# Transformer block with windowed, full and linear attention, MLP and routed experts

A Trainium2 kernel in raw Bass, and a series of changes to it. Each change is traced through the code, then its result is given.

The kernel handles eight batches as four pairs, and each pair runs through stream `A` (windowed attention, linear attention, MLP) and one pair later through stream `F` (full attention and router logits). Each stream owns four PSUM banks in `c.ps`; the tensor engine writes them, and ScalarE and VectorE take turns at reading them. After the pairs, VectorE computes the routing with help from the tensor engine and ScalarE, and four trips over two experts each read token rows, run two matmul layers with a Gelu and store the results. A gather then fetches the expert rows, and VectorE combines them into the output. Named semaphores order the engines: `need` waits for a count within trip `i`, and `need_last` waits for all trips before `i`.

## The inputs

The reference program's inputs, by name, type and shape:

~~~text
x: float32 [8, 3, 128, 128]
txt: float32 [8, 128, 192]
L0_tok_W: float32 [192, 768]
L0_tok_b: float32 [192]
L0_attn_ln1_g: float32 [192]
L0_attn_ln1_b: float32 [192]
L0_attn_attn_qkv_w: float32 [192, 576]
L0_attn_attn_qkv_b: float32 [576]
L0_attn_attn_proj_w: float32 [192, 192]
L0_attn_attn_proj_b: float32 [192]
L0_attn_ssm_qkv_w: float32 [192, 576]
L0_attn_ssm_qkv_b: float32 [576]
L0_attn_ssm_out_w: float32 [192, 192]
L0_attn_ssm_out_b: float32 [192]
L0_attn_ssm_ln_g: float32 [192]
L0_attn_ssm_ln_b: float32 [192]
L0_attn_out_w: float32 [192, 192]
L0_attn_out_b: float32 [192]
L0_attn_mlp_w1: float32 [192, 768]
L0_attn_mlp_b1: float32 [768]
L0_attn_mlp_w2: float32 [768, 192]
L0_attn_mlp_b2: float32 [192]
L0_attn_lnm_g: float32 [192]
L0_attn_lnm_b: float32 [192]
L0_ffn_ln1_w: float32 [192]
L0_ffn_ln1_b: float32 [192]
L0_ffn_ln2_w: float32 [192]
L0_ffn_ln2_b: float32 [192]
L0_ffn_attn_qkv_w: float32 [192, 576]
L0_ffn_attn_qkv_b: float32 [576]
L0_ffn_attn_proj_w: float32 [192, 192]
L0_ffn_attn_proj_b: float32 [192]
L0_ffn_w_g: float32 [192, 8]
L0_ffn_exp_fc_w: float32 [8, 192, 768]
L0_ffn_exp_fc_b: float32 [8, 1, 768]
L0_ffn_exp_proj_w: float32 [8, 768, 192]
L0_ffn_exp_proj_b: float32 [8, 1, 192]
~~~

## The kernel

This version passes the check below. Parts that the changes do not touch are left out, as marked.

~~~python
from contextlib import ExitStack
import concourse.bass as bass
from concourse import mybir
ALU = mybir.AluOpType
ACT = mybir.ActivationFunctionType
F32 = mybir.dt.float32
BF16 = mybir.dt.bfloat16
I32 = mybir.dt.int32
AX = mybir.AxisListType.X
P = 128
D = 192
HALF = 96
HEADS, HD = 12, 16
GROUPS, GH = 3, 4
BATCH, IMG, TXT = 8, 64, 128
SEQ = IMG + TXT
PAIRS, TILES = BATCH // 2, 3
COLS = 2 * SEQ
TOKENS = BATCH * SEQ
KT = 768 // P
HID = 4 * D
MT = HID // P
WINDOW = 64
EXPERTS = 8
CAP = 2 * 5 * TOKENS // (4 * EXPERTS)
CAP += CAP % 2
SLOT_TILES = 4
SLOTS = CAP // SLOT_TILES
EPS = 1e-5
SCALE = HD ** -0.5
ELU_EPS = 1e-4
DUMP = EXPERTS * CAP
ROWS = DUMP + 2 * TOKENS
W_FULL = SEQ + TXT + TXT
W_WIN = 2 * IMG + TXT + TXT
assert SLOTS <= P and CAP <= 512
class Named(dict):
    def __getattr__(self, name):
        return self[name]
TILE_AT = (P, 0, 2 * P)
IMG_COLS = (slice(TXT, SEQ), slice(SEQ, SEQ + IMG))
TXT_COLS = (slice(0, TXT), slice(SEQ + IMG, COLS))
def tile_cols(ap, t):
    return ap[:, TILE_AT[t]:TILE_AT[t] + P]
def seen_by_image(ap, s, kind, at=0):
    if kind == "full":
        return ap[:, s * SEQ - at:(s + 1) * SEQ - at]
    if s == 1:
        return ap[:, SEQ - at:SEQ + 2 * IMG - at]
    return ap[:, 0:2 * TXT].rearrange("p (a b) -> p a b", a=2)[:, :, 0:IMG]
def build(nc, d, out):
    ctx = ExitStack()
    with ctx:
        def sb(name, shape, dt=F32):
            return ctx.enter_context(nc.sbuf_tensor(name, shape, dt))
        SEM, PER = {}, {}
        def sem(name, per=1):
            SEM[name] = ctx.enter_context(nc.semaphore(name))
            PER[name] = per
            return SEM[name]
        def need(eng, name, i, k=None):
            eng.wait_ge(SEM[name], i * PER[name] + (PER[name] if k is None else k))
        def need_last(eng, name, i):
            if isinstance(i, int) and i == 0:
                return
            eng.wait_ge(SEM[name], i * PER[name])
        def apart(eng):
            eng.wait_ge(SEM["setup_pool"], FILLS)
        identf = sb("identf", [P, P])
        identb = sb("identb", [P, P], BF16)
# ... lines 71 to 89 left out
        w_g = sb("w_g", [HALF, 2, EXPERTS])
        affine = sb("affine", [HALF, 5, 2, 2])
        LN1, LNS, LNM, LNF1, LNF2 = range(5)
        def cut(buf, at, a, b):
            return buf[:, at:at + a * b].rearrange("p (a b) -> p a b", a=a)
        def stream(n):
            c = Named(n=n)
            c.ps = ctx.enter_context(nc.psum_tensor(f"ps_{n}", [P, 4, 512], F32))
            c.work = sb(f"work_{n}", [P, 2 * GROUPS * COLS + GH * W_FULL])
            c.qT = cut(c.work, 0, GROUPS, COLS)
            c.kT = cut(c.work, GROUPS * COLS, GROUPS, COLS)
            c.PT = cut(c.work, 2 * GROUPS * COLS, GH, W_FULL)
            for name, shape in (("V", [P, TILES, HEADS, 32]),
                                ("negm", [P, TILES, P]), ("rec", [P, COLS]), ("OT", [P, GROUPS, COLS]),
                                ("xln", [P, TILES, D]), ("xhat", [P, TILES, D]),
                                ("xnT", [HALF + 1, 2, COLS])):
                c[name] = sb(f"{name}_{n}", shape)
            return c
        A, F = stream("a"), stream("f")
        A.kind, F.kind = "win", "full"
        A.w, F.w = "attn", "ffn"
        hA = sb("hA", [P, TILES, D])
        hF = sb("hF", [P, TILES, D])
        xT_in = sb("xT_in", [P, KT, P])
        e_ssm = sb("e_ssm", [P, 2, COLS])
        r_ssm = sb("r_ssm", [P, COLS])
        aoT = sb("aoT", [HALF, 2, COLS])
        uT = sb("uT", [HALF + 1, 2, COLS])
        sohat = sb("sohat", [P, TILES, D])
        x2 = sb("x2", [P, TILES, D])
        hs = sb("hs", [P, TILES, D])
        g_work = sb("g_work", [P, MT * COLS])
        gT = cut(g_work, 0, MT, COLS)
        x1 = sb("x1", [P, TILES, D])
        hx_all = sb("hx_all", [P, PAIRS, TILES, D])
        xh_all = sb("xh_all", [P, PAIRS, TILES, D])
        logits = sb("logits", [P, PAIRS, TILES, EXPERTS])
        def ln(name, src, dst):
            L = Named(name=name, src=src, dst=dst)
            L.st = sb(f"{name}_st", [P, TILES, 6])
            L.mv = sb(f"{name}_mv", [P, TILES, 2])
            L.ve = sb(f"{name}_ve", [P, TILES])
            L.rs = sb(f"{name}_rs", [P, TILES])
            for s, per in (("stats", TILES), ("aggr", TILES), ("var", 1), ("rstd", 1), ("out", TILES)):
                sem(f"{name}_{s}", per)
            return L
# ... lines 136 to 158 left out
        FILLS = 15
        ready = sem("setup_pool")
        loads = ["const", "tok", "attn", "ssm", "mlp", "ffn"]
        LOADED = {n: 0 for n in loads}
        for n in loads:
            sem("ld_" + n)
        xb_dram = nc.dram_tensor("xb_rows", [ROWS, D], F32, kind="Internal").ap()
        ob_dram = nc.dram_tensor("ob_rows", [EXPERTS * CAP, D], F32, kind="Internal").ap()
        zrow = g_work[:, 0:EXPERTS * CAP // P * D // 10]
        R = Named()
        NT = PAIRS * TILES
        for name, shape, dt in (("m", [P, 2, NT], F32), ("eq", [P, NT, EXPERTS], F32),
                                ("cand", [P, NT, EXPERTS], F32), ("mc", [P, NT], F32),
                                ("first", [P, 2, NT, EXPERTS], F32), ("l2", [P, NT, EXPERTS], F32),
                                ("fb", [P, PAIRS, TILES, 2, EXPERTS], BF16), ("dm", [P, NT], F32), ("ex", [P, NT], F32),
                                ("den", [P, NT], F32), ("p", [P, 2, NT], F32),
# ... lines 175 to 177 left out
                                ("kept", [P, PAIRS, TILES, 2, EXPERTS], F32),
                                ("slotv", [P, PAIRS, TILES, 2, EXPERTS], F32),
                                ("ks", [P, PAIRS, TILES, 2], F32), ("slot", [P, PAIRS, TILES, 2], F32),
                                ("dumpv", [P, PAIRS, TILES, 2], F32),
                                ("wgt", [P, PAIRS, TILES, 2], F32),
                                ("gidx", [P, PAIRS, TILES, 2], I32), ("sidx", [P, PAIRS, TILES, 2], I32)):
            R[name] = sb("r_" + name, shape, dt)
        desc = sb("desc", [P, EXPERTS])
        ebase = sb("ebase", [P, EXPERTS])
        dump_id = sb("dump_id", [P, PAIRS, TILES, 2])
        w_fc = [sb("w_fc0", [HALF + 1, 2, HID]), w_m1]
        w_pj = [w_m2, w_tok]
        b_pj = [sb(f"b_pj{j}", [P, D]) for j in range(2)]
# ... lines 191 to 212 left out
        f_steps = ([("ln0", 0), ("ln1", 0), ("xT", 0), ("qkv", 0)]
                   + [(s, g) for g in range(GROUPS) for s in ("S", "M", "ST", "PV")]
                   + [("fproj", 0), ("ln2", 0), ("x2T", 0), ("logit", 0)])
        def steps(parts, ia, jf):
            na = len(a_steps) if ia is not None else 0
            nf = len(f_steps) if jf is not None else 0
            turns = sorted([((k + 0.5) / na, 0, k) for k in range(na)] + [((k + 0.5) / nf, 1, k) for k in range(nf)])
            for _, which, k in turns:
                name, g = (a_steps, f_steps)[which][k]
                part = parts.get(("af"[which], name))
                if part:
                    part((ia, jf)[which], g)
        def all_pairs(eng, parts):
            steps(parts, 0, None)
            steps(parts, 1, 0)
            with eng.Fori(1, PAIRS - 1) as j:
                steps(parts, j + 1, j)
            steps(parts, None, PAIRS - 1)
        block = ctx.enter_context(nc.Block())
        def stored(n, j):
            return sum(16 * (2 if m % TILES == 0 else 1) for m in range(n) if m % 2 == j)
        @block.sync
        def _(sp):
            def load(n, dst, src):
                LOADED[n] += 16
                sp.dma_start(dst, src).then_inc(SEM["ld_" + n], 16)
            def a_in(i):
                need_last(sp, "h0_ps", i)
                sp.dma_start(xT_in[:], d.xT[i]).then_inc(SEM["x_in"], 16)
                need_last(sp, "hs", i)
                need_last(sp, "a0_out", i)
                sp.dma_start(hA[:, 1:3, :], d.txt[i]).then_inc(SEM["txt_in"], 16)
# ... lines 245 to 286 left out
            def rows_in(u, j):
                need_last(sp, f"e{j}_xbT_ps", u)
                rows = xb_dram[0:EXPERTS * CAP, :].rearrange("(e t s) n -> e s t n", e=EXPERTS, s=SLOTS)
                sp.dma_start(xb[j], rows[2 * u + j]).then_inc(SEM[f"e{j}_xb_in"], 16)
            def rows_out(u, j):
                need(sp, f"e{j}_ob", u)
                rows = ob_dram.rearrange("(e t s) n -> e s t n", e=EXPERTS, s=SLOTS)
                sp.dma_start(rows[2 * u + j], ob[j]).then_inc(SEM[f"e{j}_st"], 16)
            sp.wait_ge(SEM["m1_ps"], PAIRS * PER["m1_ps"])
            sp.wait_ge(SEM["m2_ps"], PAIRS * PER["m2_ps"])
# ... lines 297 to 308 left out
            for n in range(NT):
                p, t = n // TILES, n % TILES
                sp.wait_ge(SEM["yout"], n + 1)
                if t == 0:
                    for b in range(2):
                        sp.dma_start(out[2 * p + b, 0:IMG, :], y_out[b * IMG:(b + 1) * IMG, n % 2, :]).then_inc(ysto[n % 2], 16)
                else:
                    sp.dma_start(out[2 * p + t - 1, IMG:SEQ, :], y_out[:, n % 2, :]).then_inc(ysto[n % 2], 16)
            for j in range(2):
                sp.wait_ge(ysto[j], stored(NT, j))
        @block.tensor
        def _(pe):
            def mm(out_, lhsT, rhs, start=True, stop=True, skip=False):
                return pe.matmul(out_, lhsT, rhs, start=start, stop=stop, skip_group_check=skip)
            def wait_loads(*names):
                for n in names:
                    pe.wait_ge(SEM["ld_" + n], LOADED[n])
            def turn(c, src, sem_in, done, i):
                for s in range(2):
                    for t in range(TILES):
                        need(pe, sem_in, i, t + 1)
                        last = pe.transpose(tile_cols(c.ps[0:HALF, s, 0:COLS], t), src[:, t, s * HALF:(s + 1) * HALF],
                                            identf[:])
                    last.then_inc(SEM[done], 1)
            def halves(out_, w, xT, stop=True):
                mm(out_, w(0, HALF), xT(0, HALF), True, False)
                return mm(out_, w(1, HALF + 1), xT(1, HALF + 1), False, stop)
            def a_h0(i, g):
# ... lines 337 to 341 left out
                for k in range(KT):
                    mm(A.ps[:, 0, 0:D], xT_in[:, k, :], w_tok[:, k, :], k == 0, False)
                mm(A.ps[:, 0, 0:D], ones_row[:], b_tok[:], False, True).then_inc(SEM["h0_ps"], 1)
            def xT(c):
                n = c.n
                def part(i, g):
                    if c is A:
                        if isinstance(i, int):
                            wait_loads("const")
                        need(pe, "h0", i)
                    else:
                        need_last(pe, "lg", i)
                    turn(c, c.xhat, f"{n}1_out", f"{n}_xT_ps", i)
                return part
            def qkv(c, w, done, free):
                def part(i, g):
                    if isinstance(i, int):
                        wait_loads(w)
                    if w != "ssm":
                        need(pe, f"{c.n}_xT", i)
                    for m in range(6):
                        free(i, m)
                        j = (m % 2) * GROUPS + m // 2
                        halves(c.ps[:, m % 4, 0:COLS], lambda s, k: w_qk[w][0:k, s, j, :],
                               lambda s, k: c.xnT[0:k, s, :]).then_inc(SEM[done], 1)
                    for t in range(TILES):
                        free(i, 6 + t)
                        halves(c.ps[:, (6 + t) % 4, 0:D], lambda s, k: tile_cols(c.xnT[0:k, s, :], t),
                               lambda s, k: w_v[w][0:k, s, :]).then_inc(SEM[done], 1)
                return part
            def free_soft(c):
                def free(i, m):
                    if m >= 4:
                        need(pe, f"{c.n}_{'qk'[m % 2]}", i, (m - 4) // 2 + 1)
                return free
            def free_ssm(i, m):
                if m == 1 or m == 2:
                    need(pe, "ao", i)
                if m >= 4:
                    need(pe, "s_exp", i, m - 3)
                    need(pe, "s_relu", i, m - 3)
            def S(c):
                n = c.n
                def part(i, g):
                    if g == 0:
                        need(pe, f"{n}_q", i)
                        need(pe, f"{n}_k", i)
                        need(pe, f"{n}_v", i)
                    else:
                        need(pe, f"{n}_OT", i, g)
                    for b in range(GH):
                        mm(c.ps[:, b, 0:448], identb[:], mask[c.kind][:], True, True)
                    for b in range(GH):
                        r = slice(32 * b, 32 * b + HD)
                        q, k = c.qT[r, g, :], c.kT[r, g, :]
                        for s in range(2):
                            mm(c.ps[IMG * s:IMG * (s + 1), b, 0:IMG], q[:, IMG_COLS[s]], k[:, IMG_COLS[s]],
                               False, True, True)
                        for s in range(2):
                            last = mm(c.ps[:, b, IMG + s * SEQ:IMG + (s + 1) * SEQ], q[:, TXT_COLS[s]],
                                      k[:, s * SEQ:(s + 1) * SEQ], False, True, True)
                    last.then_inc(SEM[f"{n}_S_ps"], 1)
                return part
            def M(c):
                n = c.n
                def part(i, g):
                    need(pe, f"{n}_negm", i, 2 * g + 2)
                    for t in range(TILES):
                        last = pe.transpose(tile_cols(c.ps[:, 0, 0:COLS], t), c.negm[:, t, :], identf[:])
                    last.then_inc(SEM[f"{n}_M_ps"], 1)
                return part
            def scoresT(c, rows, kind, i, g, masked):
                w0 = 2 * IMG if kind == "win" else SEQ
                if masked:
                    for b in range(GH):
                        mm(c.ps[:, b, 0:w0 + 2 * TXT], identb[:], maskT[kind][:], True, True)
                for b in range(GH):
                    r = slice(32 * b, 32 * b + rows)
                    q, k = c.qT[r, g, :], c.kT[r, g, :]
                    st = not masked
                    for s in range(2):
                        mm(c.ps[IMG * s:IMG * (s + 1), b, 0:w0], k[:, IMG_COLS[s]], seen_by_image(q, s, kind),
                           st, True, True)
                    for s in range(2):
                        last = mm(c.ps[:, b, w0 + s * TXT:w0 + (s + 1) * TXT], k[:, TXT_COLS[s]], q[:, TXT_COLS[s]],
                                  st, True, True)
                return last
            def ST(c):
                n = c.n
                def part(i, g):
                    need(pe, f"{n}_qa", i, g + 1)
                    scoresT(c, HD + 1, c.kind, i, g, True).then_inc(SEM[f"{n}_ST_ps"], 1)
                return part
            def values(c, kind, g):
                w0 = 2 * IMG if kind == "win" else SEQ
                for b in range(GH):
                    h = GH * g + b
                    for s in range(2):
                        o = c.ps[32 * b:32 * b + 32, s, :]
                        r = slice(IMG * s, IMG * s + IMG)
                        mm(o[:, TXT_COLS[s].start - s * SEQ:TXT_COLS[s].stop - s * SEQ], c.V[:, 1 + s, h, :],
                           c.PT[:, b, w0 + s * TXT:w0 + (s + 1) * TXT], True, False, True)
                        last = mm(seen_by_image(o, s, kind, s * SEQ), c.V[r, 0, h, :], c.PT[r, b, 0:w0], False, True, True)
                return last
            def PV(c):
                n = c.n
                def part(i, g):
                    need(pe, f"{n}_PT", i, g + 1)
                    values(c, c.kind, g).then_inc(SEM[f"{n}_PV_ps"], 1)
                return part
            def a_proj(i, g):
                need(pe, "a_OT", i)
                for s in range(2):
                    for k in range(GROUPS):
                        last = mm(A.ps[0:HALF, 1 + s, 0:COLS], w_proj["attn"][:, k, s * HALF:(s + 1) * HALF],
                                  A.OT[:, k, :], k == 0, k == GROUPS - 1)
                    last.then_inc(SEM["ao_ps"], 1)
            def a_sST(i, g):
                if g == 0:
                    need(pe, "s_phi", i)
                    need(pe, "s_v", i)
                else:
                    need(pe, "s_OT", i, g)
                scoresT(A, HD, "full", i, g, False).then_inc(SEM["s_ST_ps"], 1)
            def a_sPV(i, g):
                need(pe, "s_PT", i, g + 1)
                values(A, "full", g).then_inc(SEM["s_PV_ps"], 1)
            def a_so(i, g):
                need(pe, "s_OT", i)
                for t in range(TILES):
                    for k in range(GROUPS):
                        mm(A.ps[:, 1 + t, 0:D], tile_cols(A.OT[:, k, :], t), w_proj["ssm"][:, k, :], k == 0, False)
                    mm(A.ps[:, 1 + t, 0:D], ones_row[:], b_so[:], False, True).then_inc(SEM["so_ps"], 1)
            def a_soT(i, g):
                need(pe, "so_out", i)
                turn(A, sohat, "so_out", "soT_ps", i)
            def a_out(i, g):
                need(pe, "u", i)
                for t in range(TILES):
                    halves(A.ps[:, 1 + t, 0:D], lambda s, k: tile_cols(uT[0:k, s, :], t),
                           lambda s, k: w_out[0:k, s, :]).then_inc(SEM["out_ps"], 1)
            def a_mT(i, g):
                if isinstance(i, int):
                    wait_loads("mlp")
                turn(A, A.xhat, "am_out", "mT_ps", i)
# ... lines 487 to 493 left out
            def a_m2(i, g):
                need(pe, "gelu", i)
                for t in range(TILES):
                    for m in range(MT):
                        last = mm(A.ps[:, t, 0:D], tile_cols(gT[:, m, :], t), w_m2[:, m, :], m == 0, m == MT - 1)
                    last.then_inc(SEM["m2_ps"], 1)
            def f_proj(i, g):
                need(pe, "f_OT", i)
                for t in range(TILES):
                    for k in range(GROUPS):
                        last = mm(F.ps[:, 1 + t, 0:D], tile_cols(F.OT[:, k, :], t), w_proj["ffn"][:, k, :],
                                  k == 0, k == GROUPS - 1)
                    last.then_inc(SEM["fp_ps"], 1)
            def f_x2T(i, g):
                turn(F, F.xhat, "f2_out", "x2T_ps", i)
            def f_logit(i, g):
                need(pe, "x2T", i)
                for t in range(TILES):
                    o = F.ps[:, 2, t * EXPERTS:(t + 1) * EXPERTS]
                    for s in range(2):
                        last = mm(o, tile_cols(F.xnT[0:HALF, s, :], t), w_g[:, s, :], s == 0, s == 1)
                last.then_inc(SEM["lg_ps"], 1)
            all_pairs(pe, {
                ("a", "h0"): a_h0, ("a", "xT"): xT(A), ("a", "qkv"): qkv(A, "attn", "a_qkv_ps", free_soft(A)),
# ... lines 518 to 529 left out
            for s in range(TILES):
                last = mm(A.ps[:, 3, 0:64], onesb[:], R.fb[:, :, s, :, :], s == 0, s == TILES - 1)
            last.then_inc(SEM["rank_ps"], 1)
            def expert(u, j):
                n = f"e{j}_"
                need(pe, n + "xb_in", u)
                if j == 0:
                    need_last(pe, "e1_xbT", u)
                else:
                    need(pe, "e0_xbT", u)
                for s in range(2):
                    for t in range(SLOT_TILES):
                        last = pe.transpose(A.ps[0:HALF, s, t * SLOTS:(t + 1) * SLOTS],
                                            xb[j][:, t, s * HALF:(s + 1) * HALF], identf[0:SLOTS, 0:SLOTS])
                    last.then_inc(SEM[n + "xbT_ps"], 1)
                need(pe, n + "xbT", u)
                need(pe, n + "fc_in", u)
                for m in range(MT):
                    if m >= 4:
                        need(pe, n + "he", u, m - 3)
                    ps = (A.ps[:, 2 + m % 4, :] if m % 4 < 2 else F.ps[:, m % 4 - 2, :])
                    halves(ps[:, 0:CAP], lambda s, k: w_fc[j][0:k, s, m * P:(m + 1) * P],
                           lambda s, k: xbT[j][0:k, s, :]).then_inc(SEM[n + "fc_ps"], 1)
                need(pe, n + "he", u)
                need(pe, n + "pj_in", u)
                if j == 1:
                    need(pe, "e0_ob", u)
                else:
                    need_last(pe, "e1_ob", u)
                for t in range(SLOT_TILES):
                    if t >= 2:
                        need(pe, n + "ob", u, t - 1)
                    for m in range(MT):
                        last = mm(F.ps[0:SLOTS, 2 + t % 2, 0:D], heT[:, m, t * SLOTS:(t + 1) * SLOTS],
                                  w_pj[j][:, m, :], m == 0, m == MT - 1)
                    last.then_inc(SEM[n + "pj_ps"], 1)
            pe.wait_ge(SEM["slots"], 1)
            for j in range(2):
                expert(0, j)
            with pe.Fori(1, EXPERTS // 2) as u:
                for j in range(2):
                    expert(u, j)
        @block.scalar
        def _(act):
            def copy(dst, src):
                return act.activation(dst, src, ACT.Copy)
            def scaled(c, which, ps_name, done, i, dst):
                if isinstance(i, int):
                    act.wait_ge(SEM["ld_const"], LOADED["const"])
# ... lines 579 to 583 left out
            def a_h0(i, g):
                need(act, "h0_ps", i)
                need_last(act, "hs", i)
                need_last(act, "a0_out", i)
                copy(hA[:, 0, :], A.ps[:, 0, 0:D]).then_inc(SEM["h0"], 1)
            def xT(c, which):
                def part(i, g):
                    if c is A:
                        need_last(act, "m1_ps", i)
                    else:
                        need_last(act, "lg_ps", i)
                    scaled(c, which, f"{c.n}_xT_ps", f"{c.n}_xT", i, c.xnT)
                return part
            def qkv(c):
                n = c.n
                def part(i, g):
                    for m in range(3):
                        need(act, f"{n}_qkv_ps", i, 2 * m + 1)
                        copy(c.qT[:, m, :], c.ps[:, (2 * m) % 4, 0:COLS]).then_inc(SEM[f"{n}_q"], 1)
                    for t in range(TILES):
                        need(act, f"{n}_qkv_ps", i, 7 + t)
                        copy(c.V[:, t, :, 0:HD], c.ps[:, (6 + t) % 4, 0:D].rearrange("p (h e) -> p h e", e=HD))\
                            .then_inc(SEM[f"{n}_v"], 1)
                return part
            def ST(c):
                n = c.n
                w = W_WIN if c.kind == "win" else W_FULL
                def part(i, g):
                    need(act, f"{n}_ST_ps", i, g + 1)
                    if g:
                        need(act, f"{n}_PV_ps", i, g)
                    act.activation(c.PT[:, :, 0:w], c.ps[:, :, 0:w], ACT.Exp, scale=SCALE)\
                       .then_inc(SEM[f"{n}_PT"], 1)
                return part
            def a_proj(i, g):
                for s in range(2):
                    need(act, "ao_ps", i, s + 1)
                    act.activation(aoT[:, s, :], A.ps[0:HALF, 1 + s, 0:COLS], ACT.Identity,
                                   bias=affine[:, LNS, 1, s:s + 1]).then_inc(SEM["ao"], 1)
            def a_sqkv(i, g):
                for m in range(6):
                    need(act, "s_qkv_ps", i, m + 1)
                    if m >= 2:
                        need(act, "s_phi", i, m - 1)
                    act.activation(e_ssm[:, m % 2, :], A.ps[:, m % 4, 0:COLS], ACT.Exp).then_inc(SEM["s_exp"], 1)
                for t in range(TILES):
                    need(act, "s_qkv_ps", i, 7 + t)
                    copy(A.V[:, t, :, 0:HD], A.ps[:, (6 + t) % 4, 0:D].rearrange("p (h e) -> p h e", e=HD))\
                        .then_inc(SEM["s_v"], 1)
            def a_mT(i, g):
                scaled(A, LNM, "mT_ps", "mT", i, A.xnT)
            def a_m1(i, g):
                if isinstance(i, int):
                    act.wait_ge(SEM["zfill"], 160)
                for m in range(MT):
                    need(act, "m1_ps", i, m + 1)
                    act.activation(gT[:, m, :], A.ps[:, (m + 2) % 4, 0:COLS], ACT.Gelu).then_inc(SEM["gelu"], 1)
            def f_x2T(i, g):
                scaled(F, LNF2, "x2T_ps", "x2T", i, F.xnT)
# ... lines 643 to 647 left out
            act.wait_ge(SEM["dm"], 1)
            act.activation(R.ex[:], R.dm[:], ACT.Exp).then_inc(SEM["exp_d"], 1)
            def expert(u, j):
                n = f"e{j}_"
                for s in range(2):
                    need(act, n + "xbT_ps", u, s + 1)
                    act.activation(xbT[j][0:HALF, s, :], A.ps[0:HALF, s, 0:CAP], ACT.Identity,
                                   bias=affine[:, LNF2, 1, s:s + 1], scale=affine[:, LNF2, 0, s:s + 1])\
                       .then_inc(SEM[n + "xbT"], 1)
                if j == 1:
                    need(act, "e0_pj_ps", u)
                else:
                    need_last(act, "e1_pj_ps", u)
                for m in range(MT):
                    need(act, n + "fc_ps", u, m + 1)
                    ps = (A.ps[:, 2 + m % 4, :] if m % 4 < 2 else F.ps[:, m % 4 - 2, :])
                    act.activation(heT[:, m, :], ps[:, 0:CAP], ACT.Gelu).then_inc(SEM[n + "he"], 1)
            for j in range(2):
                expert(0, j)
            with act.Fori(1, EXPERTS // 2) as u:
                for j in range(2):
                    expert(u, j)
        @block.vector
        def _(dve):
            def norm(L, i):
                for t in range(TILES):
                    dve.bn_stats(L.st[:, t, :], L.src(t)).then_inc(SEM[L.name + "_stats"], 1)
                need(dve, L.name + "_stats", i)
                dve.memset(carrier[:], 0.0)
                for t in range(TILES):
                    dve.bn_aggr(L.mv[:, t, :], L.st[:, t, :]).then_inc(SEM[L.name + "_aggr"], 1)
                need(dve, L.name + "_rstd", i)
                for t in range(TILES):
                    dve.tensor_scalar(L.dst(t), L.src(t), L.mv[:, t, 0:1], L.rs[:, t:t + 1],
                                      ALU.subtract, ALU.mult).then_inc(SEM[L.name + "_out"], 1)
            def a_ln0(i, g):
                need(dve, "h0", i)
                need(dve, "txt_in", i)
                norm(a0, i)
            def a_ln1(i, g):
                need(dve, "a0_out", i)
                norm(a1, i)
            def f_ln0(i, g):
                need(dve, "hF", i)
                norm(f0, i)
            def f_ln1(i, g):
                need(dve, "f0_out", i)
                norm(f1, i)
            def qkv(c):
                n = c.n
                def part(i, g):
                    for m in range(3):
                        need(dve, f"{n}_qkv_ps", i, 2 * m + 2)
                        dve.tensor_copy(c.kT[:, m, :], c.ps[:, (2 * m + 1) % 4, 0:COLS]).then_inc(SEM[f"{n}_k"], 1)
                return part
            def S(c):
                n = c.n
                def part(i, g):
                    need(dve, f"{n}_S_ps", i, g + 1)
                    if g:
                        need(dve, f"{n}_M_ps", i, g)
                    m = c.negm[:].rearrange("p t (h e) -> p h t e", e=32)
                    dve.tensor_reduce(m[:, :, 0, HD], c.ps[:, :, 0:IMG], AX, ALU.max, negate=True)\
                       .then_inc(SEM[f"{n}_negm"], 1)
                    dve.tensor_reduce(m[:, :, 1:3, HD],
                                      c.ps[:, :, IMG:IMG + 2 * SEQ].rearrange("p h (t k) -> p h t k", t=2),
                                      AX, ALU.max, negate=True).then_inc(SEM[f"{n}_negm"], 1)
                return part
            def M(c):
                n = c.n
                def part(i, g):
                    need(dve, f"{n}_M_ps", i, g + 1)
                    dve.tensor_tensor(c.qT[:, g, :], c.ps[:, 0, 0:COLS], c.qT[:, g, :], ALU.add)\
                       .then_inc(SEM[f"{n}_qa"], 1)
                return part
            def divide(c, pre, i, g, eps):
                need(dve, pre + "PV_ps", i, g + 1)
                dve.memset(carrier[:], 0.0)
                rec = c.rec[:].rearrange("p (s k) -> p s k", s=2)
                o = c.ps[:, 0:2, 0:SEQ]
                dve.stream_shuffle(rec, o, [HD] * 32).then_inc(SEM[pre + "shuf"], 1)
                need(dve, pre + "shuf", i, g + 1)
                if eps:
                    dve.tensor_scalar(c.rec[:], c.rec[:], eps, None, ALU.add).then_inc(SEM[pre + "eps"], 1)
                    need(dve, pre + "eps", i, g + 1)
                dve.reciprocal(c.rec[:], c.rec[:]).then_inc(SEM[pre + "rec"], 1)
                need(dve, pre + "rec", i, g + 1)
                dve.tensor_tensor(c.OT[:, g, :].rearrange("p (s k) -> p s k", s=2), o, rec, ALU.mult)\
                   .then_inc(SEM[pre + "OT"], 1)
            def PV(c):
                return lambda i, g: divide(c, c.n + "_", i, g, 0.0)
            def a_sqkv(i, g):
                for m in range(6):
                    dst = (A.qT if m % 2 == 0 else A.kT)[:, m // 2, :]
                    need(dve, "s_exp", i, m + 1)
                    if m:
                        need(dve, "s_phi", i, m)
                    dve.tensor_scalar(r_ssm[:], A.ps[:, m % 4, 0:COLS], 0.0, ELU_EPS, ALU.max, ALU.add)\
                       .then_inc(SEM["s_relu"], 1)
                    need(dve, "s_relu", i, m + 1)
                    dve.scalar_tensor_tensor(out=dst, in0=e_ssm[:, m % 2, :], scalar=1.0, in1=r_ssm[:],
                                             op0=ALU.min, op1=ALU.add).then_inc(SEM["s_phi"], 1)
            def a_sST(i, g):
                need(dve, "s_ST_ps", i, g + 1)
                if g:
                    need(dve, "s_PV_ps", i, g)
                dve.tensor_tensor(A.PT, A.ps[:, :, 0:W_FULL],
                                  keep01[:].unsqueeze(1).to_broadcast([P, GH, W_FULL]), ALU.mult)\
                   .then_inc(SEM["s_PT"], 1)
            def a_sPV(i, g):
                if g == 0:
                    need(dve, "ao", i)
                divide(A, "s_", i, g, 1e-4 / SCALE)
            def a_so(i, g):
                need(dve, "so_ps", i)
                norm(so, i)
            def a_soT(i, g):
                need(dve, "ao", i)
                for s in range(2):
                    need(dve, "soT_ps", i, s + 1)
                    dve.scalar_tensor_tensor(out=uT[0:HALF, s, :], in0=A.ps[0:HALF, s, 0:COLS],
                                             scalar=affine[:, LNS, 0, s:s + 1], in1=aoT[:, s, :],
                                             op0=ALU.mult, op1=ALU.add).then_inc(SEM["u"], 1)
            def a_out(i, g):
                need_last(dve, "hx2", i)
# ... lines 773 to 776 left out
            def a_lnm(i, g):
                need(dve, "x2", i)
                norm(am, i)
# ... lines 780 to 792 left out
            def f_ln2(i, g):
                need(dve, "x1", i)
                norm(f2, i)
            def f_ln1_guarded(i, g):
                need_last(dve, "xh", i)
                f_ln1(i, g)
            def f_logit(i, g):
                need(dve, "lg_ps", i)
                dve.tensor_copy(logits[:, i, :, :], F.ps[:, 2, 0:TILES * EXPERTS]
                                .rearrange("p (t e) -> p t e", t=TILES)).then_inc(SEM["lg"], 1)
# ... lines 803 to 814 left out
            def link(ins):
                done[0] += 1
                ins.then_inc(SEM["route"], 1)
                dve.wait_ge(SEM["route"], done[0])
# ... lines 819 to 821 left out
            desc_b = desc[:].unsqueeze(1).to_broadcast([P, NT, EXPERTS])
            def per_expert(ap):
                return ap.unsqueeze(2).to_broadcast([P, NT, EXPERTS])
            for k in range(2):
# ... lines 826 to 834 left out
                else:
                    for kk in range(2):
                        last = dve.tensor_copy(R.fb[:, :, :, kk, :],
                                               R.first[:, kk, :, :].rearrange("p (a t) e -> p a t e", t=TILES))
                        if kk == 0:
                            link(last)
                    last.then_inc(SEM["fbcast"], 1)
            dve.tensor_tensor(R.dm[:], R.m[:, 1, :], R.m[:, 0, :], ALU.subtract).then_inc(SEM["dm"], 1)
            dve.wait_ge(SEM["exp_d"], 1)
# ... lines 844 to 877 left out
            dve.tensor_copy(R.sidx[:], R.dumpv[:]).then_inc(SEM["slots"], 1)
            def expert(u, j):
                n = f"e{j}_"
                need(dve, n + "bp_in", u)
                need_last(dve, n + "st", u)
                for t in range(SLOT_TILES):
                    need(dve, n + "pj_ps", u, t + 1)
                    dve.tensor_tensor(ob[j][:, t, :], F.ps[0:SLOTS, 2 + t % 2, 0:D], b_pj[j][0:SLOTS, :], ALU.add)\
                       .then_inc(SEM[n + "ob"], 1)
            for j in range(2):
                expert(0, j)
            with dve.Fori(1, EXPERTS // 2) as u:
                for j in range(2):
                    expert(u, j)
            for n in range(NT):
                p, t = n // TILES, n % TILES
                dve.wait_ge(gat[n % 4], 32 * (n // 4 + 1))
                dve.scalar_tensor_tensor(out=y_mid[:, n % 2, :], in0=g_rows[:, n % 4, 0, :], scalar=R.wgt[:, p, t, 0:1],
                                         in1=hx_all[:, p, t, :], op0=ALU.mult, op1=ALU.add).then_inc(SEM["ymid"], 1)
                dve.wait_ge(SEM["ymid"], n + 1)
                if n >= 2:
                    dve.wait_ge(ysto[n % 2], stored(n, n % 2))
                dve.scalar_tensor_tensor(out=y_out[:, n % 2, :], in0=g_rows[:, n % 4, 1, :], scalar=R.wgt[:, p, t, 1:2],
                                         in1=y_mid[:, n % 2, :], op0=ALU.mult, op1=ALU.add).then_inc(SEM["yout"], 1)
        @block.gpsimd
        def _(pool):
# ... lines 904 to 914 left out
                def part(i, g):
                    need(pool, L.name + "_aggr", i)
                    pool.tensor_tensor(L.ve[:], L.mv[:, :, 1], eps[:], ALU.add)\
                        .then_inc(SEM[L.name + "_var"], 1)
                    need(pool, L.name + "_var", i)
                    pool.tensor_tensor(L.rs[:], L.ve[:], neghalf[:], ALU.pow).then_inc(SEM[L.name + "_rstd"], 1)
# ... lines 921 to 953 left out
            for n in range(NT):
                p, t = n // TILES, n % TILES
                if n >= 4:
                    pool.wait_ge(SEM["yout"], n - 3)
                for k in range(2):
                    pool.indirect_dma_start(out=g_rows[:, n % 4, k, :], out_offset=None, in_=ob_dram,
                                            in_offset=bass.IndirectOffsetOnAxis(ap=R.gidx[:, p, t, k:k + 1], axis=0))\
                        .then_inc(gat[n % 4], 16)
def constants(np):
    bf = np.dtype("bfloat16")
    i_txt, j_txt = np.arange(IMG, SEQ), np.arange(IMG, SEQ)
    c = {}
    pos = np.stack([np.concatenate([np.arange(IMG), SEQ + np.arange(IMG)]),
                    IMG + np.arange(TXT), SEQ + IMG + np.arange(TXT)])
    seq = [np.concatenate([i_txt, np.arange(IMG)]), np.arange(SEQ)]
    for kind, off in (("win", -40960.0), ("full", -1e30)):
        def valid(i, j):
            ok = j <= i
            return ok & (j > i - WINDOW) if kind == "win" else ok
        img_q = np.arange(P)[:, None] % IMG
        txt_q = IMG + np.arange(P)[:, None]
        m = np.concatenate([valid(img_q, np.arange(IMG)[None])] + [valid(txt_q, s[None]) for s in seq], 1)
        c["mask_" + kind] = np.where(m, 0.0, off).astype(bf)
        w0 = 2 * IMG if kind == "win" else SEQ
        t = valid(i_txt[None], j_txt[:, None])
        q0 = seq if kind == "full" else [s[s < 2 * IMG] for s in seq]
        q0 = np.repeat(np.stack(q0), IMG, axis=0)
        mT = np.concatenate([valid(q0, np.arange(P)[:, None] % IMG), t, t], 1)
        c["maskT_" + kind] = np.where(mT, 0.0, off).astype(bf)
        if kind == "full":
            c["keep01"] = mT.astype(np.float32)
    c["identf"] = np.eye(P, dtype=np.float32)
    c["identb"] = np.eye(P).astype(bf)
    c["order"] = np.stack([pos[s][:, None] < pos[t][None] for s in range(TILES) for t in range(TILES)], 1).astype(bf)
    c["desc"] = np.tile(np.arange(EXPERTS, 0, -1, dtype=np.float32), (P, 1))
    c["ebase"] = np.tile(CAP * np.arange(EXPERTS, dtype=np.float32), (P, 1))
    n = np.arange(PAIRS * TILES).reshape(PAIRS, TILES)[None, :, :, None] * P + np.arange(P)[:, None, None, None]
    c["dump_id"] = (DUMP + TOKENS * np.arange(2)[None, None, None, :] + n).astype(np.float32)
    return c
# ... lines 993 to 1002 left out
    def biased(w, b):
        r = z((HALF + 1, 2, w.shape[1]), np.float32)
        r[0:HALF] = w.reshape(2, HALF, -1).transpose(1, 0, 2)
        r[HALF, 1] = b
        return r
# ... lines 1008 to 1030 left out
             ("L0_attn_lnm_g", "L0_attn_lnm_b"), ("L0_ffn_ln1_w", "L0_ffn_ln1_b"), ("L0_ffn_ln2_w", "L0_ffn_ln2_b"))
    o["affine"] = np.stack([np.stack([f[k].reshape(2, HALF) for k in ab]) for ab in norms]).transpose(3, 0, 1, 2)
    o["e_fc"] = np.stack([biased(f["L0_ffn_exp_fc_w"][e], f["L0_ffn_exp_fc_b"][e, 0]) for e in range(EXPERTS)])
    o["e_pj"] = f["L0_ffn_exp_proj_w"].reshape(EXPERTS, MT, P, D).transpose(0, 2, 1, 3)
    o["e_bpj"] = f["L0_ffn_exp_proj_b"].reshape(EXPERTS, 1, D)
    return o
def kernel(**inputs):
    import numpy as np
    import concourse.bacc as bacc
    from concourse.bass_utils import run_bass_kernel_spmd as run
    nc = bacc.Bacc("TRN2", target_bir_lowering=False, num_devices=1)
    arrays = {k: np.ascontiguousarray(v) for k, v in {**constants(np), **layout(np, inputs)}.items()}
    d = Named({k: nc.dram_tensor(k + "_dram", a.shape, mybir.dt.from_np(a.dtype), kind="ExternalInput").ap()
               for k, a in arrays.items()})
    out = nc.dram_tensor("out_dram", (BATCH, SEQ, D), F32, kind="ExternalOutput").ap()
    build(nc, d, out)
    r = run(nc, [{k + "_dram": a for k, a in arrays.items()}], core_ids=[0])
    return r.results[0]["out_dram"]
~~~

## The check

Each version is built for the chip and then run in the instruction-level simulator with its race detector on. The run must end, and the outputs must be finite and agree with the reference within bounds. A version can fail by a data race (a PSUM bank conflict among them), a semaphore race, a deadlock, NaN or inf, wrong values, a read of memory that it has not written, or a refusal by the build. The simulator fills memory that was never written with NaN and refuses most reads of bytes that still belong to an earlier tile.

## Change 1, to the kernel above

~~~diff
--- before.py
+++ after.py
@@ -884,9 +884,7 @@
                     need(dve, n + "pj_ps", u, t + 1)
                     dve.tensor_tensor(ob[j][:, t, :], F.ps[0:SLOTS, 2 + t % 2, 0:D], b_pj[j][0:SLOTS, :], ALU.add)\
                        .then_inc(SEM[n + "ob"], 1)
-            for j in range(2):
-                expert(0, j)
-            with dve.Fori(1, EXPERTS // 2) as u:
+            with dve.Fori(0, EXPERTS // 2) as u:
                 for j in range(2):
                     expert(u, j)
             for n in range(NT):
~~~

The vector engine's expert loop now runs all its trips inside `dve.Fori(0, EXPERTS // 2)`, where the first trip was written out before the loop. Two things are to be checked: whether `need_last` on `e0_st` and `e1_st` lets the first trip through when `u` is a register, and whether the `e0_ob` and `e1_ob` counts still match what the other engines wait for.

`need_last` returns early only for `isinstance(i, int) and i == 0`. With `u` a register it issues `eng.wait_ge(SEM[name], i * PER[name])`. In the first trip that product is 0 whatever `PER` holds, and any semaphore satisfies a wait for 0, so `need_last(dve, n + "st", u)` lets both experts through. In trips 1 to 3 it asks for the stores of all earlier trips before `ob[j]` is overwritten.

Each `expert` call issues `SLOT_TILES` = 4 `tensor_tensor` instructions, each adding 1 to `e0_ob` or `e1_ob`. `EXPERTS // 2` is 4, so four looped trips add 16 per semaphore, the same as one written-out trip plus three looped ones, and in the same order of `j`. The waits in trip 0 on `bp_in` and `pj_ps` become `0 * PER` plus the same addend as with the integer 0.

`u` selects no buffer here: `ob[j]`, `b_pj[j]` and `F.ps` depend on `j` and `t` alone. PE's `need(pe, n + "ob", u, t - 1)` and SP's `need(sp, f"e{j}_ob", u)` therefore meet the counts they expect.

Verdict: it passes the check.

Result: the version passed the check.

## Change 2, on top of change 1

This one passes the check and is taken as given; a later change starts from it.

~~~diff
--- before.py
+++ after.py
@@ -1,4 +1,5 @@
 from contextlib import ExitStack
+from types import SimpleNamespace
 import concourse.bass as bass
 from concourse import mybir
 ALU = mybir.AluOpType
@@ -34,9 +35,6 @@
 W_FULL = SEQ + TXT + TXT
 W_WIN = 2 * IMG + TXT + TXT
 assert SLOTS <= P and CAP <= 512
-class Named(dict):
-    def __getattr__(self, name):
-        return self[name]
 TILE_AT = (P, 0, 2 * P)
 IMG_COLS = (slice(TXT, SEQ), slice(SEQ, SEQ + IMG))
 TXT_COLS = (slice(0, TXT), slice(SEQ + IMG, COLS))
@@ -93,7 +91,7 @@
         def cut(buf, at, a, b):
             return buf[:, at:at + a * b].rearrange("p (a b) -> p a b", a=a)
         def stream(n):
-            c = Named(n=n)
+            c = SimpleNamespace(n=n)
             c.ps = ctx.enter_context(nc.psum_tensor(f"ps_{n}", [P, 4, 512], F32))
             c.work = sb(f"work_{n}", [P, 2 * GROUPS * COLS + GH * W_FULL])
             c.qT = cut(c.work, 0, GROUPS, COLS)
@@ -103,7 +101,7 @@
                                 ("negm", [P, TILES, P]), ("rec", [P, COLS]), ("OT", [P, GROUPS, COLS]),
                                 ("xln", [P, TILES, D]), ("xhat", [P, TILES, D]),
                                 ("xnT", [HALF + 1, 2, COLS])):
-                c[name] = sb(f"{name}_{n}", shape)
+                setattr(c, name, sb(f"{name}_{n}", shape))
             return c
         A, F = stream("a"), stream("f")
         A.kind, F.kind = "win", "full"
@@ -111,7 +109,7 @@
         hA = sb("hA", [P, TILES, D])
         hF = sb("hF", [P, TILES, D])
         xT_in = sb("xT_in", [P, KT, P])
-        e_ssm = sb("e_ssm", [P, 2, COLS])
+        e_ssm = sb("e_ssm", [P, COLS])
         r_ssm = sb("r_ssm", [P, COLS])
         aoT = sb("aoT", [HALF, 2, COLS])
         uT = sb("uT", [HALF + 1, 2, COLS])
@@ -125,7 +123,7 @@
         xh_all = sb("xh_all", [P, PAIRS, TILES, D])
         logits = sb("logits", [P, PAIRS, TILES, EXPERTS])
         def ln(name, src, dst):
-            L = Named(name=name, src=src, dst=dst)
+            L = SimpleNamespace(name=name, src=src, dst=dst)
             L.st = sb(f"{name}_st", [P, TILES, 6])
             L.mv = sb(f"{name}_mv", [P, TILES, 2])
             L.ve = sb(f"{name}_ve", [P, TILES])
@@ -165,7 +163,7 @@
         xb_dram = nc.dram_tensor("xb_rows", [ROWS, D], F32, kind="Internal").ap()
         ob_dram = nc.dram_tensor("ob_rows", [EXPERTS * CAP, D], F32, kind="Internal").ap()
         zrow = g_work[:, 0:EXPERTS * CAP // P * D // 10]
-        R = Named()
+        R = SimpleNamespace()
         NT = PAIRS * TILES
         for name, shape, dt in (("m", [P, 2, NT], F32), ("eq", [P, NT, EXPERTS], F32),
                                 ("cand", [P, NT, EXPERTS], F32), ("mc", [P, NT], F32),
@@ -181,7 +179,7 @@
                                 ("dumpv", [P, PAIRS, TILES, 2], F32),
                                 ("wgt", [P, PAIRS, TILES, 2], F32),
                                 ("gidx", [P, PAIRS, TILES, 2], I32), ("sidx", [P, PAIRS, TILES, 2], I32)):
-            R[name] = sb("r_" + name, shape, dt)
+            setattr(R, name, sb("r_" + name, shape, dt))
         desc = sb("desc", [P, EXPERTS])
         ebase = sb("ebase", [P, EXPERTS])
         dump_id = sb("dump_id", [P, PAIRS, TILES, 2])
@@ -224,8 +222,7 @@
                     part((ia, jf)[which], g)
         def all_pairs(eng, parts):
             steps(parts, 0, None)
-            steps(parts, 1, 0)
-            with eng.Fori(1, PAIRS - 1) as j:
+            with eng.Fori(0, PAIRS - 1) as j:
                 steps(parts, j + 1, j)
             steps(parts, None, PAIRS - 1)
         block = ctx.enter_context(nc.Block())
@@ -564,9 +561,7 @@
                                   w_pj[j][:, m, :], m == 0, m == MT - 1)
                     last.then_inc(SEM[n + "pj_ps"], 1)
             pe.wait_ge(SEM["slots"], 1)
-            for j in range(2):
-                expert(0, j)
-            with pe.Fori(1, EXPERTS // 2) as u:
+            with pe.Fori(0, EXPERTS // 2) as u:
                 for j in range(2):
                     expert(u, j)
         @block.scalar
@@ -623,9 +618,9 @@
             def a_sqkv(i, g):
                 for m in range(6):
                     need(act, "s_qkv_ps", i, m + 1)
-                    if m >= 2:
-                        need(act, "s_phi", i, m - 1)
-                    act.activation(e_ssm[:, m % 2, :], A.ps[:, m % 4, 0:COLS], ACT.Exp).then_inc(SEM["s_exp"], 1)
+                    if m:
+                        need(act, "s_phi", i, m)
+                    act.activation(e_ssm[:], A.ps[:, m % 4, 0:COLS], ACT.Exp).then_inc(SEM["s_exp"], 1)
                 for t in range(TILES):
                     need(act, "s_qkv_ps", i, 7 + t)
                     copy(A.V[:, t, :, 0:HD], A.ps[:, (6 + t) % 4, 0:D].rearrange("p (h e) -> p h e", e=HD))\
@@ -662,9 +657,7 @@
                     need(act, n + "fc_ps", u, m + 1)
                     ps = (A.ps[:, 2 + m % 4, :] if m % 4 < 2 else F.ps[:, m % 4 - 2, :])
                     act.activation(heT[:, m, :], ps[:, 0:CAP], ACT.Gelu).then_inc(SEM[n + "he"], 1)
-            for j in range(2):
-                expert(0, j)
-            with act.Fori(1, EXPERTS // 2) as u:
+            with act.Fori(0, EXPERTS // 2) as u:
                 for j in range(2):
                     expert(u, j)
         @block.vector
@@ -745,7 +738,8 @@
                     dve.tensor_scalar(r_ssm[:], A.ps[:, m % 4, 0:COLS], 0.0, ELU_EPS, ALU.max, ALU.add)\
                        .then_inc(SEM["s_relu"], 1)
                     need(dve, "s_relu", i, m + 1)
-                    dve.scalar_tensor_tensor(out=dst, in0=e_ssm[:, m % 2, :], scalar=1.0, in1=r_ssm[:],
+                    need(dve, "s_exp", i, m + 1)
+                    dve.scalar_tensor_tensor(out=dst, in0=e_ssm[:], scalar=1.0, in1=r_ssm[:],
                                              op0=ALU.min, op1=ALU.add).then_inc(SEM["s_phi"], 1)
             def a_sST(i, g):
                 need(dve, "s_ST_ps", i, g + 1)
@@ -958,7 +952,8 @@
                                             in_offset=bass.IndirectOffsetOnAxis(ap=R.gidx[:, p, t, k:k + 1], axis=0))\
                         .then_inc(gat[n % 4], 16)
 def constants(np):
-    bf = np.dtype("bfloat16")
+    import ml_dtypes
+    bf = ml_dtypes.bfloat16
     i_txt, j_txt = np.arange(IMG, SEQ), np.arange(IMG, SEQ)
     c = {}
     pos = np.stack([np.concatenate([np.arange(IMG), SEQ + np.arange(IMG)]),
@@ -1032,6 +1027,8 @@
     o["e_pj"] = f["L0_ffn_exp_proj_w"].reshape(EXPERTS, MT, P, D).transpose(0, 2, 1, 3)
     o["e_bpj"] = f["L0_ffn_exp_proj_b"].reshape(EXPERTS, 1, D)
     return o
+class Named(dict):
+    __getattr__ = dict.__getitem__
 def kernel(**inputs):
     import numpy as np
     import concourse.bacc as bacc
~~~

## Change 3, to the kernel above

~~~diff
--- before.py
+++ after.py
@@ -415,16 +415,16 @@
                 if masked:
                     for b in range(GH):
                         mm(c.ps[:, b, 0:w0 + 2 * TXT], identb[:], maskT[kind][:], True, True)
-                for b in range(GH):
-                    r = slice(32 * b, 32 * b + rows)
-                    q, k = c.qT[r, g, :], c.kT[r, g, :]
-                    st = not masked
-                    for s in range(2):
-                        mm(c.ps[IMG * s:IMG * (s + 1), b, 0:w0], k[:, IMG_COLS[s]], seen_by_image(q, s, kind),
-                           st, True, True)
-                    for s in range(2):
-                        last = mm(c.ps[:, b, w0 + s * TXT:w0 + (s + 1) * TXT], k[:, TXT_COLS[s]], q[:, TXT_COLS[s]],
-                                  st, True, True)
+                heads = [slice(32 * b, 32 * b + rows) for b in range(GH)]
+                st = not masked
+                for s in range(2):
+                    for b, r in enumerate(heads):
+                        mm(c.ps[IMG * s:IMG * (s + 1), b, 0:w0], c.kT[r, g, IMG_COLS[s]],
+                           seen_by_image(c.qT[r, g, :], s, kind), st, True, True)
+                for s in range(2):
+                    for b, r in enumerate(heads):
+                        last = mm(c.ps[:, b, w0 + s * TXT:w0 + (s + 1) * TXT], c.kT[r, g, TXT_COLS[s]],
+                                  c.qT[r, g, TXT_COLS[s]], st, True, True)
                 return last
             def ST(c):
                 n = c.n
~~~

In `scoresT`, the image and text score matmuls now run with `s` in the outer loop and the heads in the inner loop. Two things are to be checked: whether each matmul's start flag in the new order leaves every region of `c.ps` with its intended sum, masked or not, and whether the increment on `last` covers every matmul that the softmax side reads.

With `masked`, `maskT[kind]` first goes with start True into columns `0:w0 + 2 * TXT` of every bank `b`; `st = not masked` then gives False to all 16 score matmuls. Bank `b` takes the scores of head `b` alone, so no later start clears its bits. Image matmul `s` covers partitions `IMG * s` to `IMG * (s + 1)` of columns `0:w0`; text matmul `s` covers the 128 columns from `w0 + s * TXT`. These four areas are disjoint and fill the masked width: one mask plus one score per element.

Unmasked, every matmul has start True. A start clears accumulate bits, not data, and each area is written once. Neighbouring matmuls now use different row groups, but head `b` keeps rows from `32 * b` and its own bank `b`, so row groups share no bank.

`last` is the text matmul of `s` = 1, `b` = 3, issued last. The Trainium skill's page on TensorE states that matmuls complete in program order even when tiles overlap, so the `ST_ps` or `s_ST_ps` increment covers all 16.

Verdict: it passes the check.

Result: the version passed the check.

## Change 4, to the kernel above

~~~diff
--- before.py
+++ after.py
@@ -391,15 +391,15 @@
                         need(pe, f"{n}_OT", i, g)
                     for b in range(GH):
                         mm(c.ps[:, b, 0:448], identb[:], mask[c.kind][:], True, True)
-                    for b in range(GH):
-                        r = slice(32 * b, 32 * b + HD)
-                        q, k = c.qT[r, g, :], c.kT[r, g, :]
-                        for s in range(2):
-                            mm(c.ps[IMG * s:IMG * (s + 1), b, 0:IMG], q[:, IMG_COLS[s]], k[:, IMG_COLS[s]],
+                    heads = [slice(32 * b, 32 * b + HD) for b in range(GH)]
+                    for s in range(2):
+                        for b, r in enumerate(heads):
+                            mm(c.ps[IMG * s:IMG * (s + 1), b, 0:IMG], c.qT[r, g, IMG_COLS[s]], c.kT[r, g, IMG_COLS[s]],
                                False, True, True)
-                        for s in range(2):
-                            last = mm(c.ps[:, b, IMG + s * SEQ:IMG + (s + 1) * SEQ], q[:, TXT_COLS[s]],
-                                      k[:, s * SEQ:(s + 1) * SEQ], False, True, True)
+                    for s in range(2):
+                        for b, r in enumerate(heads):
+                            last = mm(c.ps[:, b, IMG + s * SEQ:IMG + (s + 1) * SEQ], c.qT[r, g, TXT_COLS[s]],
+                                      c.kT[r, g, s * SEQ:(s + 1) * SEQ], False, True, True)
                     last.then_inc(SEM[f"{n}_S_ps"], 1)
                 return part
             def M(c):
~~~

In the tensor engine's `S`, the score matmuls now run with `s` outside and the heads inside, all image matmuls before the text ones. Two things are to be checked: whether every score matmul still accumulates onto the mask written to its bank of `c.ps`, and whether the `S_ps` increment on `last` follows completion of all four heads' matmuls.

The loop `mm(c.ps[:, b, 0:448], identb[:], mask[c.kind][:], True, True)` runs for all four banks before any score matmul, setting the accumulate bits of 448 columns on 128 partitions. All 16 score matmuls pass start False. Image matmul `s` adds to partitions `IMG * s` to `IMG * (s + 1)` of columns 0 to 63; text matmul `s` adds to the 192 columns from `IMG + s * SEQ`, and 64 + 2 * 192 is 448. The areas are disjoint, so each element receives its mask and one score in either order.

Of the score matmuls, only those of head `b` write bank `b`, and their operands start at partition `32 * b`. Heads that now follow each other use different row groups, and each also has a different bank, so no two row groups meet in one.

`last` is bound last at `s` = 1, `b` = 3 of the text loop, the final matmul issued. Matmuls complete in program order on the tensor engine, so its `S_ps` increment follows all 16. VectorE's `need(dve, f"{n}_S_ps", i, g + 1)` stands before both `tensor_reduce` reads of the four banks.

Verdict: it passes the check.

Result: the version passed the check.

## Change 5, on top of change 2

~~~diff
--- before.py
+++ after.py
@@ -40,11 +40,11 @@
 TXT_COLS = (slice(0, TXT), slice(SEQ + IMG, COLS))
 def tile_cols(ap, t):
     return ap[:, TILE_AT[t]:TILE_AT[t] + P]
-def seen_by_image(ap, s, kind, at=0):
+def seen_by_image(ap, s, kind):
     if kind == "full":
-        return ap[:, s * SEQ - at:(s + 1) * SEQ - at]
+        return ap[:, s * SEQ:(s + 1) * SEQ]
     if s == 1:
-        return ap[:, SEQ - at:SEQ + 2 * IMG - at]
+        return ap[:, SEQ:SEQ + 2 * IMG]
     return ap[:, 0:2 * TXT].rearrange("p (a b) -> p a b", a=2)[:, :, 0:IMG]
 def build(nc, d, out):
     ctx = ExitStack()
@@ -433,12 +433,12 @@
                 w0 = 2 * IMG if kind == "win" else SEQ
                 for b in range(GH):
                     h = GH * g + b
+                    o = c.ps[32 * b:32 * b + 32, 0, :]
                     for s in range(2):
-                        o = c.ps[32 * b:32 * b + 32, s, :]
                         r = slice(IMG * s, IMG * s + IMG)
-                        mm(o[:, TXT_COLS[s].start - s * SEQ:TXT_COLS[s].stop - s * SEQ], c.V[:, 1 + s, h, :],
+                        mm(o[:, TXT_COLS[s]], c.V[:, 1 + s, h, :],
                            c.PT[:, b, w0 + s * TXT:w0 + (s + 1) * TXT], True, False, True)
-                        last = mm(seen_by_image(o, s, kind, s * SEQ), c.V[r, 0, h, :], c.PT[r, b, 0:w0], False, True, True)
+                        last = mm(seen_by_image(o, s, kind), c.V[r, 0, h, :], c.PT[r, b, 0:w0], False, True, True)
                 return last
             def PV(c):
                 n = c.n
@@ -725,14 +725,14 @@
                     need(dve, pre + "eps", i, g + 1)
                 dve.reciprocal(c.rec[:], c.rec[:]).then_inc(SEM[pre + "rec"], 1)
                 need(dve, pre + "rec", i, g + 1)
-                dve.tensor_tensor(c.OT[:, g, :].rearrange("p (s k) -> p s k", s=2), o, rec, ALU.mult)\
+                dve.tensor_tensor(c.OT[:, g, :], c.ps[:, 0, 0:COLS], c.rec[:], ALU.mult)\
                    .then_inc(SEM[pre + "OT"], 1)
             def PV(c):
                 return lambda i, g: divide(c, c.n + "_", i, g, 0.0)
             def a_sqkv(i, g):
                 for m in range(6):
                     dst = (A.qT if m % 2 == 0 else A.kT)[:, m // 2, :]
-                    need(dve, "s_exp", i, m + 1)
+                    need(dve, "s_qkv_ps", i, m + 1)
                     if m:
                         need(dve, "s_phi", i, m)
                     dve.tensor_scalar(r_ssm[:], A.ps[:, m % 4, 0:COLS], 0.0, ELU_EPS, ALU.max, ALU.add)\
~~~

The change puts both sequences' outputs from `values` in bank 0 of `c.ps`, reads that bank in `divide`'s multiply, and makes `a_sqkv` wait on `s_qkv_ps`. Two things are to be checked: whether the second sequence's starting matmul leaves the first's sums intact, and whether `stream_shuffle` fills `c.rec` from the columns that `values` writes.

For each head, `o = c.ps[32 * b:32 * b + 32, 0, :]` now serves both `s`. The matmuls of `s` = 0 write columns 0 to 191, those of `s` = 1 columns 192 to 383. The second text matmul's start clears bits, not data, and nothing later adds to columns 0 to 191, so those sums survive the start.

The image matmuls take `c.V[r, 0, h, :]` with `r` = 0:64, then 64:128. These are two row tiles of one mode, and both write one quadrant of bank 0. The Trainium skill's page on PSUM states that such writes collide unless software synchronises them. Between them stands only the 128-row text matmul; no wait orders the pair. Stream `a`'s first `PV` already races at head 0.

At the second place, `stream_shuffle` still reads `c.ps[:, 0:2, 0:SEQ]`, so columns 192 to 383 of `c.rec` come from bank 1, which `values` no longer writes. `a_sqkv` also leaves `Exp` and `tensor_scalar` unordered on one bank. Both faults come later: `divide` waits for `PV_ps`, and the linear-attention matmuls follow `a_proj`, which waits for `a_OT`.

Verdict: it fails with a data race.

Result: the version failed with a data race.

~~~text
PsumBankConflict: PSUM bank conflict (core 0): PE WRITE(ps_a) and the earlier PE WRITE(ps_a) both use PSUM bank 0, partitions 0-31, and nothing orders them: the earlier instruction is PE instruction #76 and engine PE is only synchronized with PE instructions through #74. PSUM collision: two Tensor Engine matmuls from different row tiles (stationary operands at SBUF partitions 0 and 64, tiling mode 64x32) write the same PSUM bank quadrant (partitions 0-31 and 0-31) without ordering. The PE array runs different row tiles of one tiling mode concurrently; on trn2 this is NRT error 1004 (PSUM_COLLISION) at 4 or more fp32 columns per matmul and silently wrong sums at 1-2 columns. Order the two with a semaphore wait, or put them on different banks. (neuron-cc's scheduler fences such pairs, in a pass concourse does not run; Tile serializes the accesses to each PSUM bank.)
[cut]
~~~
